# Weight norms for the W1/W2 rescaling moved from ScalarE squares to TensorE Gram products with a VectorE trace

A Trainium2 kernel in raw Bass, reviewed for correctness before it was run.

## The reference

~~~python
import numpy as np
import jax
import jax.numpy as jnp
def _softmax(x, axis=-1):
    return jax.nn.softmax(x, axis=axis)
def _gelu(x):
    return jax.nn.gelu(x, approximate=True)
def _silu(x):
    return jax.nn.silu(x)
def _sigmoid(x):
    return jax.nn.sigmoid(x)
def _layernorm(x, axis=-1, eps=1e-05):
    m = jnp.mean(x, axis=axis, keepdims=True)
    v = jnp.var(x, axis=axis, keepdims=True)
    return (x - m) / jnp.sqrt(v + eps)
def _scatter_add(tgt, idx, src, axis=0):
    return tgt.at[idx].add(src)
def _segment_sum(src, seg, n):
    return jax.ops.segment_sum(src, seg, n)
kernel_name = 'mk_xattn_ffn_d1_seqx_r4_f4103c'
def setup_inputs(seed: int=0):
    np.random.seed(seed)
    _w = jnp.asarray
    def _rec_inputs():
        import jax
        import jax.numpy as jnp
        _rk = jax.random.key(seed)
        x = -7.109e-05 + 0.9999 * jax.random.normal(jax.random.fold_in(_rk, 1), (4, 512, 512), jnp.float32)
        _lenS = 512 - jax.random.randint(jax.random.fold_in(_rk, 7), (4,), 0, max(1, 512 // 4) + 1, jnp.int32)
        _lenS2 = 512 - jax.random.randint(jax.random.fold_in(_rk, 8), (4,), 0, max(1, 512 // 4) + 1, jnp.int32)
        _ctx_512P = jax.random.normal(jax.random.fold_in(_rk, 11), (4, 16, 128), jnp.float32)
        _ctx_512c = jax.random.dirichlet(jax.random.fold_in(_rk, 511), 0.3 * jnp.ones((16,), jnp.float32), (4, 512))
        _ctx_512t = jnp.einsum('bsk,bkd->bsd', _ctx_512c, _ctx_512P)
        _ctx_512t = _ctx_512t * jax.lax.rsqrt(jnp.mean(jnp.square(_ctx_512t)) + 1e-12) * 0.953939
        ctx_512 = 2.81802e-05 + 1.00001 * (_ctx_512t + 0.3 * jax.random.normal(jax.random.fold_in(_rk, 611), (4, 512, 128), jnp.float32))
        return (x, ctx_512)
    x, ctx_512 = _rec_inputs()
    def _L0_xattn_setup():
        import jax, jax.numpy as jnp
        import numpy as np
        EPS = 1e-06
        IMAGE_DIMS = 512
        key = jax.random.key(seed)
        k1, k2, k3 = jax.random.split(key, 3)
        B, I, J, D = (16, 512, 512, 128)
        p = jax.random.normal(k1, (B, I, J), dtype=jnp.float32)
        k_v = jax.random.normal(k2, (B, J, D), dtype=jnp.float32)
        W_k = jax.random.normal(k3, (D, D), dtype=jnp.float32) * (1.0 / np.sqrt(D))
        b_k = jnp.zeros((D,), dtype=jnp.float32)
        ln_gamma = jnp.ones((J,), dtype=jnp.float32)
        ln_beta = jnp.zeros((J,), dtype=jnp.float32)
        return {'p': p, 'k_v': k_v, 'W_k': W_k, 'b_k': b_k, 'ln_gamma': ln_gamma, 'ln_beta': ln_beta}
    _L0_xattn_all = _L0_xattn_setup()
    _L0_xattn_in = {k: v for k, v in _L0_xattn_all.items() if k in ('W_k', 'b_k', 'ln_gamma', 'ln_beta')}
    del _L0_xattn_all
    def _L0_ffn_setup():
        import jax, jax.numpy as jnp
        import numpy as np
        TOP_K = 2
        key = jax.random.key(seed)
        ks = jax.random.split(key, 5)
        B, T, D, E, H = (4, 512, 512, 8, 352)
        s = 1.0 / np.sqrt(D)
        sh = 1.0 / np.sqrt(H)
        return {'x': jax.random.normal(ks[0], (B, T, D), dtype=jnp.float32), 'Wg': jax.random.normal(ks[1], (E, D), dtype=jnp.float32) * s, 'W1': jax.random.normal(ks[2], (E, H, D), dtype=jnp.float32) * s, 'W2': jax.random.normal(ks[3], (E, H, D), dtype=jnp.float32) * s, 'W3': jax.random.normal(ks[4], (E, D, H), dtype=jnp.float32) * sh}
    _L0_ffn_all = _L0_ffn_setup()
    _L0_ffn_in = {k: v for k, v in _L0_ffn_all.items() if k in ('Wg', 'W1', 'W2', 'W3')}
    del _L0_ffn_all
    return {'x': x, 'ctx_512': ctx_512, 'L0_xattn_W_k': _L0_xattn_in['W_k'], 'L0_xattn_b_k': _L0_xattn_in['b_k'], 'L0_xattn_ln_gamma': _L0_xattn_in['ln_gamma'], 'L0_xattn_ln_beta': _L0_xattn_in['ln_beta'], 'L0_ffn_Wg': _L0_ffn_in['Wg'], 'L0_ffn_W1': _L0_ffn_in['W1'], 'L0_ffn_W2': _L0_ffn_in['W2'], 'L0_ffn_W3': _L0_ffn_in['W3']}
def reference(x, ctx_512, L0_xattn_W_k, L0_xattn_b_k, L0_xattn_ln_gamma, L0_xattn_ln_beta, L0_ffn_Wg, L0_ffn_W1, L0_ffn_W2, L0_ffn_W3):
    import jax
    import jax.numpy as jnp
    def _L0_xattn_ref(p, k_v, W_k, b_k, ln_gamma, ln_beta):
        import jax, jax.numpy as jnp
        import numpy as np
        EPS = 1e-06
        IMAGE_DIMS = 512
        kv = k_v @ W_k.T + b_k
        out = jnp.einsum('bij,bjd->bid', p, kv)
        scale = IMAGE_DIMS ** (-0.5)
        sim = jnp.einsum('bid,bjd->bij', out, kv) * scale
        mu = jnp.mean(sim, axis=-1, keepdims=True)
        var = jnp.var(sim, axis=-1, keepdims=True)
        sim = (sim - mu) * jax.lax.rsqrt(var + EPS) * ln_gamma + ln_beta
        attn = jax.nn.softmax(sim, axis=-1)
        return attn
    def _L0_ffn_ref(x, Wg, W1, W2, W3):
        import jax, jax.numpy as jnp
        import numpy as np
        TOP_K = 2
        E = Wg.shape[0]
        scores = jnp.einsum('btd,ed->bte', x, Wg)
        topk_s, topk_i = jax.lax.top_k(scores, TOP_K)
        probs = jax.nn.softmax(topk_s, axis=-1)
        onehot = (topk_i[..., None] == jnp.arange(E)).astype(x.dtype)
        w = jnp.einsum('btk,btke->bte', probs, onehot)
        y = jnp.zeros_like(x)
        for e in range(E):
            h = jax.nn.silu(jnp.einsum('btd,hd->bth', x, W1[e])) * jnp.einsum('btd,hd->bth', x, W2[e])
            y = y + w[..., e:e + 1] * jnp.einsum('bth,dh->btd', h, W3[e])
        return y
    x = x + _L0_xattn_ref(_layernorm(x, axis=-1), ctx_512, L0_xattn_W_k, L0_xattn_b_k, L0_xattn_ln_gamma, L0_xattn_ln_beta)
    x = x + _L0_ffn_ref(_layernorm(x, axis=-1), L0_ffn_Wg, L0_ffn_W1, L0_ffn_W2, L0_ffn_W3)
    return x
_drawn_inputs = setup_inputs
def setup_inputs(seed=0):
    import zlib
    import numpy as np
    out = dict(_drawn_inputs(seed))
    spreads = {'L0_xattn_b_k': (0.0, 2.0),
     'L0_xattn_ln_gamma': (1.0, 0.6),
     'L0_xattn_ln_beta': (0.0, 2.0)}
    factors = {'ctx_512': 2.93, 'L0_xattn_W_k': 5.095}
    for name, (base, spread) in spreads.items():
        noise = np.random.default_rng([zlib.crc32(name.encode()), seed]).standard_normal(out[name].shape)
        drawn = base * np.exp(spread * noise) if base else spread * noise
        out[name] = jnp.asarray(drawn.astype(out[name].dtype))
    for name, factor in factors.items():
        out[name] = (out[name] * factor).astype(out[name].dtype)
    return out
~~~

## The kernel before

This version passed the check below.

Parts that the change does not touch are left out, as marked.

~~~python
from contextlib import ExitStack
import numpy as np
import concourse.bass as bass
from concourse import mybir
ALU = mybir.AluOpType
ACT = mybir.ActivationFunctionType
F32, F16, BF16, I32, U32 = mybir.dt.float32, mybir.dt.float16, mybir.dt.bfloat16, mybir.dt.int32, mybir.dt.uint32
AX = mybir.AxisListType
P = 128
B, N, D = 4, 512, 512
C = 128
E, H = 8, 352
T = B * N
TPB = N // P
G = T // P
DC = D // P
HCH = [(0, 128), (128, 128), (256, 96)]
HC = len(HCH)
TOPK = 2
NT = (TOPK * T + E * (P - 1)) // P
NQ = NT + 1
ROW = D + 4
XEPS, SEPS = 1e-5, 1e-6
NTHR = T // P
W12N, W3N = DC * 2 * H, HC * D
WH = W12N // 2
RING = 4
WARM_GATHER = 28
NSCALE = 2.0 ** 10
WSCALE = 2.0 ** 15
# ... lines 31 to 34 left out
def build(nc, x, xT, ctxT, wkT, bk, gamma, beta, wgT, w12, w3, out):
    ctx = ExitStack()
    with ctx:
        def sb(name, shape, dt=F32):
            return ctx.enter_context(nc.sbuf_tensor(name, shape, dt))
        def sem(name):
            return ctx.enter_context(nc.semaphore(name))
        bank = [ctx.enter_context(nc.psum_tensor(f"bank{i}", [P, 512], F32)) for i in range(8)]
        n_table = nc.dram_tensor("n_table", [T, ROW], F32, kind="Internal").ap()
        Wp = sb("Wp", [P, E * 2 * W12N], F16)
        W3 = sb("W3", [P, E * W3N])
        wst = [W3[:, k * W12N:(k + 1) * W12N] for k in range(RING)]
        stage = sb("stage", [P, 2 * W12N])
        w3p = [stage[:, o:o + W3N].bitcast(F16) for o in (2 * W12N - W3N, DC * N)]
        xT_s = stage[:, 0:DC * N]
        ctx_s = stage[:, DC * N:DC * N + T]
        wjunk = stage[:, DC * N + T:DC * N + T + WH // 2].bitcast(BF16)
        wk_s = sb("wk_s", [P, C])
        bk_s = sb("bk_s", [P, 1])
        wg_s = sb("wg_s", [P, DC, E])
        gam_s = sb("gam_s", [P, N])
        beta_s = sb("beta_s", [P, N])
        x_s = sb("x_s", [P, TPB, D])
        kv_s = sb("kv_s", [P, N])
        kvg_s = sb("kvg_s", [P, N])
        kvj_s = sb("kvj_s", [P, TPB, C])
        G_s = sb("G_s", [P, C])
        oT_s = sb("oT_s", [P, N])
        prod_s = sb("prod_s", [P, N])
        L_s = sb("L_s", [P, 2, N])
        x1_s = sb("x1_s", [P, 2, D])
        n_s = sb("n_s", [P, 2, D])
        nT_s = sb("nT_s", [P, 2, D])
        junk = sb("junk", [P, D])
        ident = sb("ident", [P, P])
        below = sb("below", [P, P], F16)
        ones16 = sb("ones16", [P, P], F16)
        iota = sb("iota", [P, P])
        thr = sb("thr", [P, NTHR])
        tok1 = sb("tok1", [P, G])
        dump1 = sb("dump1", [P, 1])
        half = sb("half", [P, 1])
        inv_d = sb("inv_d", [P, 1])
        eps_x = sb("eps_x", [P, 1])
        spare_v = sb("spare_v", [1, 16])
        spare_a = sb("spare_a", [P, 2])
        spare_p = sb("spare_p", [1, 16])
        ones = sb("ones", [P, P])
        guard = sb("guard", [P, E])
        wsq = sb("wsq", [P, 2, 2])
        wsum = sb("wsum", [P, 2])
        wrs = sb("wrs", [P, 2])
        wrec = sb("wrec", [P, 2])
        wscale = sb("wscale", [P, E])
        winv = sb("winv", [P, E])
        winvh = sb("winvh", [P, E])
        w3sq = sb("w3sq", [P, E])
        w3sum = sb("w3sum", [P, E])
        w3rs = sb("w3rs", [P, E])
        w3sc = sb("w3sc", [P, E])
        w3rec = sb("w3rec", [P, E])
        yinv = sb("yinv", [P, E])
        zero8 = sb("zero8", [P, E])
        ksum = sb("ksum", [P, 1])
        kneg = sb("kneg", [P, 1])
# ... lines 100 to 150 left out
        hid = [x1_s[:, k, 0:H] for k in range(2)]
        hT = [n_s[:, k, 0:HC * P].bitcast(F16).rearrange("p (k c m) -> p k (c m)", k=2, m=P) for k in range(2)]
        ym = [oT_s[:, :], kvj_s[:, :, :].rearrange("p a n -> p (a n)")]
        wm = sb("wm", [P, 2])
        wsel = sb("wsel", [P, 2])
        wmul = sb("wmul", [P, 2])
        s_const = sem("s_const")
        s_key = sem("s_key")
        s_gam = sem("s_gam")
        s_cin = sem("s_cin")
        s_zst = sem("s_zst")
        s_xT = sem("s_xT")
        s_xl = [sem(f"s_xl{i}") for i in range(TPB)]
        s_w = [sem(f"s_wl{i}") for i in range(RING)]
        s_w3 = [sem(f"s_w3_{i}") for i in range(E)]
        s_wq, s_wqp, s_wsum, s_wmax, s_wrs, s_wsc, s_wrec, s_winv = [
            sem(n) for n in ("s_wq", "s_wqp", "s_wsum", "s_wmax", "s_wrs", "s_wsc", "s_wrec", "s_winv")]
        s_hi, s_lo = sem("s_hi"), sem("s_lo")
        s_w3q, s_w3qp, s_w3s, s_w3r, s_w3sc, s_w3rec, s_yinv, s_yt = [
            sem(n) for n in ("s_w3q", "s_w3qp", "s_w3s", "s_w3r", "s_w3sc", "s_w3rec", "s_yinv", "s_yt")]
        s_w3h, s_w3l = sem("s_w3h"), sem("s_w3l")
        s_stx = [sem(f"s_stx{i}") for i in range(2)]
        s_stn = [sem(f"s_stn{i}") for i in range(2)]
        s_wst = sem("s_wst")
        s_zr = sem("s_zr")
        s_ngam = sem("s_ngam")
        s_kvp, s_kv, s_kneg, s_kvc, s_kvjp, s_kvj = [sem(n) for n in ("s_kvp", "s_kv", "s_kneg", "s_kvc", "s_kvjp", "s_kvj")]
        s_Gp, s_G, s_op, s_o, s_ogp, s_prod, s_mp, s_msq, s_kvg = [
            sem(n) for n in ("s_Gp", "s_G", "s_op", "s_o", "s_ogp", "s_prod", "s_mp", "s_msq", "s_kvg")]
        s_dl, s_ed, s_wd, s_w1, s_w2, s_wi = [sem(n) for n in ("s_dl", "s_ed", "s_wd", "s_w1", "s_w2", "s_wi")]
        s_bn, s_mv, s_va, s_al, s_S, s_T, s_L, s_E, s_ei, s_x1 = [
            sem(n) for n in ("s_bn", "s_mv", "s_va", "s_al", "s_S", "s_T", "s_L", "s_E", "s_ei", "s_x1")]
# ... lines 183 to 192 left out
        NCONST = 15
# ... lines 194 to 222 left out
        FIRST, PAIRS = 3, (NT - 2 - 3) // 2
# ... lines 224 to 237 left out
        def _(eng):
# ... lines 239 to 250 left out
            def load_w12(e):
                wait(eng, s_lo, 2 * (e - RING) + 2)
                eng.dma_start(wst[e % RING], w12[e]).then_inc(s_w[e % RING], 16)
            def load_w3(e):
                first = min(E - 1, RING + (e * W3N + W3N - 1) // W12N)
# ... lines 256 to 299 left out
        def _(eng):
            eng.memset(ident[:, :], 0.0).then_inc(s_const, 1)
            eng.memset(below[:, :], 1.0).then_inc(s_const, 1)
            eng.memset(ones[:, :], 1.0).then_inc(s_const, 1)
            eng.memset(half[:, :], -0.5).then_inc(s_const, 1)
            eng.memset(inv_d[:, :], 1.0 / D).then_inc(s_const, 1)
            eng.memset(eps_x[:, :], XEPS).then_inc(s_const, 1)
            eng.memset(guard[:, :], 1e-30).then_inc(s_const, 1)
            eng.wait_ge(s_const, 7)
            eng.affine_select(out=ident[:, :], in_=ident[:, :], compare_op=ALU.not_equal, fill=1.0, base=0,
                              pattern=[[-1, P]], channel_multiplier=1).then_inc(s_const, 1)
            eng.affine_select(out=below[:, :], in_=below[:, :], compare_op=ALU.is_gt, fill=0.0, base=0,
                              pattern=[[1, P]], channel_multiplier=-1).then_inc(s_const, 1)
            eng.memset(ones16[:, :], 1.0).then_inc(s_const, 1)
            eng.memset(zero8[:, :], 0.0).then_inc(s_const, 1)
            for dst, step, n, first, mul in ((iota, 1, P, 0, 0), (thr, P, NTHR, 0, 0), (tok1, P, G, 1, 1), (dump1, 0, 1, T + 1, 1)):
                eng.iota(dst[:, :], [[step, n]], base=first, channel_multiplier=mul,
                         allow_small_or_imprecise_dtypes=True).then_inc(s_const, 1)
            def scale(b, i):
                g, k = g_of(b, i), i % 2
# ... lines 320 to 322 left out
            def norm(b, i):
                g, k = g_of(b, i), i % 2
                eng.wait_ge(s_sq, g + 1)
                eng.tensor_tensor(vd[:, k:k + 1], ssq[:, k:k + 1], inv_d[:, :], ALU.mult).then_inc(s_vd, 1)
                eng.wait_ge(s_vd, g + 1)
                eng.tensor_tensor(vr[:, k:k + 1], vd[:, k:k + 1], eps_x[:, :], ALU.add).then_inc(s_vr, 1)
                eng.wait_ge(s_vr, g + 1)
                wait(eng, s_n, g - 1)
                eng.tensor_tensor(rstd[:, k:k + 1], vr[:, k:k + 1], half[:, :], ALU.pow).then_inc(s_rs, 1)
                hold(eng, 0, (s_rs, g + 1), (s_stn[k], 16 * (b * TPB // 2 + i // 2)), (s_nTp, g - 1))
                eng.tensor_scalar(n_s[:, k, :], x1_s[:, k, :], xneg[:, k:k + 1], rstd[:, k:k + 1], ALU.add, ALU.mult).then_inc(s_n, 1)
            def gamma_keys(b):
                eng.wait_ge(s_kvc, b + 1)
                wait(eng, s_ngam, 2)
                wait(eng, s_S, TPB * b)
                eng.tensor_tensor(kvg_s[:, :], kv_s[:, :], gam_s[:, :], ALU.mult).then_inc(s_kvg, 1)
            def slot(b, i):
                bn_, in_ = lead(b, i)
# ... lines 341 to 343 left out
                if n % 2 == 1 and 0 <= (n - 1) // 2 < E:
                    k = (n - 1) // 2
                    eng.wait_ge(s_wmax, k + 1)
                    wait(eng, s_winv, 2 * (k - 1))
                    eng.tensor_tensor(wrs[:, k % 2:k % 2 + 1], wsum[:, k % 2:k % 2 + 1], half[:, :], ALU.pow).then_inc(s_wrs, 1)
                b1, i1 = lag(b, i, 1)
                if real(b1):
# ... lines 351 to 357 left out
            eng.wait_ge(s_ohq, 1)
            eng.wait_ge(s_const, NCONST)
            eng.tensor_tensor(oh_q.rearrange("p (g k) q -> p g (k q)", k=TOPK), oh_q.rearrange("p (g k) q -> p g (k q)", k=TOPK),
                              tok1[:, :, None].to_broadcast([P, G, TOPK * NQ]), ALU.mult).then_inc(s_rq, 1)
            eng.wait_ge(s_idx, 1)
            for i in range(2):
# ... lines 364 to 378 left out
            def body(j, r):
                gather(j + 1, r)
                t = 2 * j + r - 1
                if exists(t):
                    eng.tensor_copy(scol[:, 1 - r:2 - r], sidx[:, bass.ds(t, 1)]).then_inc(s_scc, 1)
                    hold(eng, 2, (s_scc, t + 1), (s_y, t + 1), (s_sct, 16 * t))
                    eng.indirect_dma_start(out=out, out_offset=bass.IndirectOffsetOnAxis(ap=scol[:, 1 - r:2 - r], axis=0),
                                           in_=ym[1 - r], in_offset=None, compute_op=ALU.add).then_inc(s_sct, 16)
            gather(0, 0)
            gather(0, 1)
            eng.wait_ge(s_w3s, 1)
            eng.tensor_tensor(w3rs[:, :], w3sum[:, :], half[:, 0:1].to_broadcast([P, E]), ALU.pow).then_inc(s_w3r, 1)
            eng.wait_ge(s_idx, 2)
            expert_tiles(eng, body)
        @block.scalar
        def _(eng):
            eng.wait_ge(s_const, 4)
            eng.activation(spare_a[:, 0:1], half[:, :], ACT.Exp)
            def kv_evac(b):
                eng.wait_ge(s_kvp, b + 1)
                wait(eng, s_kvg, b)
                wait(eng, s_kneg, b)
                eng.activation(kv_s[:, :], bank[0][:, :], ACT.Identity, bias=bk_s[:, 0:1], accum_out=ksum[:, 0:1]).then_inc(s_kv, 1)
            def kvj_evac(b):
                eng.wait_ge(s_kvjp, b + 1)
# ... lines 404 to 416 left out
            def slot(b, i):
# ... lines 418 to 423 left out
                if real(b):
# ... lines 425 to 427 left out
                    eng.activation(L_s[:, k, :], L_s[:, k, :], ACT.Exp, scale=-1.0, bias=lmin[:, k:k + 1],
                                   accum_out=esum[:, k:k + 1]).then_inc(s_E, 1)
                bn_, in_ = lead(b, i)
                if real(bn_):
                    scaled(bn_, in_)
                b1, i1 = lag(b, i, 1)
                if real(b1):
                    g, k = g_of(b1, i1), i1 % 2
                    eng.wait_ge(s_xn, g + 1)
                    wait(eng, s_vd, g - 1)
                    wait(eng, s_sq, g)
                    eng.activation(junk[:, :], x1_s[:, k, :], ACT.Square, bias=xneg[:, k:k + 1],
                                   accum_out=ssq[:, k:k + 1]).then_inc(s_sq, 1)
                if i == 2 and real(b + 1):
                    o_evac(b + 1)
                if i == 3 and real(b + 2):
                    kv_evac(b + 2)
                if i == 0 and real(b + 1):
                    kvj_evac(b + 1)
                if real(b3) and i3 == 3:
                    eng.wait_ge(s_dl, b3 + 1)
                    cols = bass.ds(b3 * TPB, TPB)
                    eng.activation(edl[:, cols], dlt[:, cols], ACT.Exp).then_inc(s_ed, 1)
            def squares(k, h):
                eng.wait_ge(s_w[k % RING], 16 * (k // RING + 1))
                wait(eng, s_wqp, k - 1)
                wait(eng, s_wq, 2 * k + h)
                eng.activation(wjunk, wst[k % RING][:, h * WH:(h + 1) * WH], ACT.Square,
                               accum_out=wsq[:, k % 2, h:h + 1]).then_inc(s_wq, 1)
            def weights(n):
                if n // 2 + 1 < E:
                    squares(n // 2 + 1, n % 2)
                k, h = n // 2 - 1, n % 2
                if 0 <= k < E:
                    eng.wait_ge(s_wsc, k + 1)
                    eng.activation(Wp[:, 2 * k * W12N + h * WH:2 * k * W12N + (h + 1) * WH], wst[k % RING][:, h * WH:(h + 1) * WH],
                                   ACT.Copy, scale=wscale[:, k:k + 1]).then_inc(s_hi, 1)
            eng.wait_ge(s_key, 16 * 3)
            kv_evac(0)
            kvj_evac(0)
            o_evac(0)
            squares(0, 0)
            squares(0, 1)
            batches(slot, None, weights)
            for e in range(E):
                eng.wait_ge(s_w3[e], 16)
                wait(eng, s_w3q, e)
                eng.activation(w3junk, W3[:, e * W3N:(e + 1) * W3N], ACT.Square, accum_out=w3sq[:, e:e + 1]).then_inc(s_w3q, 1)
            eng.activation(spare_a[:, 1:2], half[:, :], ACT.Silu)
            def mT_evac(j, r):
                t = 2 * j + r
                if exists(t):
                    eng.wait_ge(s_mTp, t + 1)
                    wait(eng, s_bp, t - 1)
                    eng.activation(nTm[r][:, 0:D], bank[5][:, :], ACT.Copy, scale=NSCALE).then_inc(s_mT, 1)
            def w3_high(t, r, e, c):
                if not exists(t):
                    return
# ... lines 486 to 488 left out
            def tile(j, r):
# ... lines 490 to 506 left out
                if exists(t - 1):
                    eng.wait_ge(s_yp, t)
                    eng.wait_ge(s_wm, t)
                    wait(eng, s_sct, 16 * (t - 2))
                    eng.activation(ym[1 - r], bank[4 if r else 7][:, :], ACT.Copy, scale=wm[:, 1 - r:2 - r]).then_inc(s_y, 1)
            eng.wait_ge(s_et, 1)
            eng.wait_ge(s_tab, 1)
            eng.wait_ge(s_winv, 2 * E)
            mT_evac(0, 0)
            mT_evac(0, 1)
# ... lines 517 to 519 left out
        def _(eng):
            def centre_keys(b):
                eng.wait_ge(s_kv, b + 1)
                eng.tensor_scalar(kneg[:, :], ksum[:, :], -1.0 / N, None, ALU.mult).then_inc(s_kneg, 1)
                eng.wait_ge(s_kneg, b + 1)
                eng.tensor_scalar(kv_s[:, :], kv_s[:, :], kneg[:, 0:1], None, ALU.add).then_inc(s_kvc, 1)
            def gram_copy(b):
                eng.wait_ge(s_Gp, b + 1)
                wait(eng, s_ogp, b)
                eng.tensor_scalar(G_s[:, :], bank[0][:, 0:C], 1.0 / N, None, ALU.mult).then_inc(s_G, 1)
            def square_in(b):
                eng.wait_ge(s_ogp, b + 1)
                eng.wait_ge(s_o, b + 1)
                wait(eng, s_mp, b)
                eng.tensor_tensor(prod_s[:, :], bank[0][:, :], oT_s[:, :], ALU.mult).then_inc(s_prod, 1)
            def mean_square(b):
                eng.wait_ge(s_mp, b + 1)
                eng.tensor_scalar(msq[:, :], bank[1][:, 0:TPB], N * SEPS * XEPS, None, ALU.add).then_inc(s_msq, 1)
            def x_stats(b, i):
                g, k = g_of(b, i), i % 2
# ... lines 540 to 543 left out
            def scale_in(b, i):
# ... lines 545 to 547 left out
                wait(eng, s_al, g - 1)
                eng.tensor_scalar(va[:, k:k + 1], mv[:, k, 1:2], N * SEPS, msq[:, i:i + 1], ALU.mult, ALU.add).then_inc(s_va, 1)
            def router(b):
                cols = bass.ds(b * TPB, TPB)
                eng.wait_ge(s_ti, TPB * (b + 1) + 1)
                eng.tensor_tensor(dlt[:, cols], top[:, :, 1],
                                  top[:, :, 0], ALU.subtract).then_inc(s_dl, 1)
                eng.tensor_copy(wrow[:, cols, 2:4], topi[:, :, 0:2]).then_inc(s_wi, 1)
            def router_weights(b):
                cols = bass.ds(b * TPB, TPB)
                eng.wait_ge(s_ed, b + 1)
                eng.tensor_scalar(wden[:, cols], edl[:, cols], 1.0, None, ALU.add).then_inc(s_wd, 1)
                eng.wait_ge(s_wd, b + 1)
                w1 = wrow[:, cols, 0:1].rearrange("p g a -> p (g a)")
                w2 = wrow[:, cols, 1:2].rearrange("p g a -> p (g a)")
                eng.reciprocal(w1, wden[:, cols]).then_inc(s_w1, 1)
                eng.wait_ge(s_w1, b + 1)
                eng.tensor_tensor(w2, edl[:, cols], w1, ALU.mult).then_inc(s_w2, 1)
            def weight_sums(k):
                eng.wait_ge(s_wqp, k + 1)
                wait(eng, s_wrs, k - 1)
                cols = slice(k % 2, k % 2 + 1)
                eng.tensor_reduce(wsum[:, cols], bank[7][:, E:E + 2], AX.X, ALU.add).then_inc(s_wsum, 1)
                eng.wait_ge(s_wsum, k + 1)
                eng.tensor_tensor(wsum[:, cols], wsum[:, cols], guard[:, 0:1], ALU.max).then_inc(s_wmax, 1)
            def weight_scale(k):
                eng.wait_ge(s_wrs, k + 1)
                r = wrs[:, k % 2:k % 2 + 1]
                eng.tensor_scalar(wscale[:, k:k + 1], r, WSCALE, None, ALU.mult).then_inc(s_wsc, 1)
                eng.tensor_scalar(winvh[:, k:k + 1], r, 2.0 ** 7 / (WSCALE * NSCALE), None, ALU.mult).then_inc(s_winv, 1)
                eng.reciprocal(wrec[:, k % 2:k % 2 + 1], r).then_inc(s_wrec, 1)
                eng.wait_ge(s_wrec, k + 1)
                eng.tensor_scalar(winv[:, k:k + 1], wrec[:, k % 2:k % 2 + 1], 1.0 / (WSCALE * NSCALE), None, ALU.mult).then_inc(s_winv, 1)
            def weights(n):
                if n % 2 == 1 and 0 <= (n - 1) // 2 < E:
                    weight_scale((n - 1) // 2)
                k, h = (n - 3) // 2, (n - 3) % 2
                if 0 <= k < E:
                    eng.wait_ge(s_hi, 2 * k + h + 1)
                    cols = slice(h * WH, (h + 1) * WH)
                    high = Wp[:, 2 * k * W12N:(2 * k + 1) * W12N]
                    low = Wp[:, (2 * k + 1) * W12N:(2 * k + 2) * W12N]
                    eng.scalar_tensor_tensor(low[:, cols], wst[k % RING][:, cols], wscale[:, k:k + 1], high[:, cols],
                                             ALU.mult, ALU.subtract).then_inc(s_lo, 1)
            def slot(b, i):
                if i == 3 and real(b + 1):
# ... lines 594 to 605 left out
                if real(b1):
# ... lines 607 to 613 left out
                    eng.scalar_tensor_tensor(x1_s[:, k, :], L_s[:, k, :], einv[:, k:k + 1], x_s[:, i1, :], ALU.mult, ALU.add,
                                             accum_out=xsum[:, k:k + 1]).then_inc(s_x1, 1)
                    eng.wait_ge(s_x1, g + 1)
                    eng.tensor_scalar(xneg[:, k:k + 1], xsum[:, k:k + 1], -1.0 / D, None, ALU.mult).then_inc(s_xn, 1)
                if i == TPB - 1 and real(bn_):
                    mean_square(bn_)
# ... lines 620 to 627 left out
                if real(b3):
                    g = g_of(b3, i3)
                    eng.wait_ge(s_scp, g + 3)
                    eng.wait_ge(s_ti, g + 1)
                    eng.tensor_copy(sc[:, :], bank[7][:, 0:E]).then_inc(s_sc, 1)
                    hold(eng, 5, (s_sc, g + 2))
                    eng.max(top[:, i3, :], sc[:, :]).then_inc(s_top, 1)
                    hold(eng, 6, (s_top, g + 1))
                    eng.max_index(topi[:, i3, :], top[:, i3, :], sc[:, :]).then_inc(s_ti, 1)
                    if i3 == 3:
                        router(b3)
                        if b < B:
                            router_weights(b3)
                if n % 2 == 0 and 0 <= n // 2 < E:
                    weight_sums(n // 2)
            eng.memset(spare_v[:, 12:13], 0.0).then_inc(s_scp, 1)
            eng.memset(spare_v[:, 13:14], 0.0).then_inc(s_scp, 1)
            eng.memset(spare_v[:, 14:15], 0.0).then_inc(s_sc, 1)
            eng.memset(spare_v[:, 15:16], 0.0).then_inc(s_ti, 1)
            centre_keys(0)
            eng.wait_ge(s_gam, 16 * 2)
            eng.tensor_scalar(gam_s[:, :], gam_s[:, :], -1.0, None, ALU.mult).then_inc(s_ngam, 1)
            eng.tensor_scalar(beta_s[:, :], beta_s[:, :], -1.0, None, ALU.mult).then_inc(s_ngam, 1)
            gram_copy(0)
            batches(slot)
            steps = [0]
            def then(ins):
                steps[0] += 1
                ins.then_inc(s_r, 1)
                eng.wait_ge(s_r, steps[0])
            eng.wait_ge(s_const, NCONST)
            eng.wait_ge(s_wi, B)
            eng.wait_ge(s_op, B)
            eng.tensor_tensor(oh[:, :, :, :], wrow[:, :, 2:4, None].to_broadcast([P, G, TOPK, E]),
                              iota[:, None, None, 0:E].to_broadcast([P, G, TOPK, E]), ALU.is_equal).then_inc(s_oh, 1)
            router_weights(B - 1)
            eng.wait_ge(s_cntp, 1)
            then(eng.tensor_reduce(cnt[:, :], bank[1][:, 0:G * TOPK * E].rearrange("p (c e) -> p e c", e=E), AX.X, ALU.add))
            then(eng.tensor_tensor(cmp_n[:, :, :], cnt[:, :, None].to_broadcast([P, E, NTHR]),
                                   thr[:, None, :].to_broadcast([P, E, NTHR]), ALU.is_gt))
            then(eng.tensor_reduce(ntile[:, :], cmp_n[:, :, :], AX.X, ALU.add))
# ... lines 669 to 684 left out
            eng.tensor_tensor(oh_q, qf[:, :, None].to_broadcast([P, G * TOPK, NQ]),
                              iota[:, None, 0:NQ].to_broadcast([P, G * TOPK, NQ]), ALU.is_equal).then_inc(s_ohq, 1)
            for h in range(2):
                cols = slice(h * G * TOPK // 2, (h + 1) * G * TOPK // 2)
                eng.tensor_tensor(oh_r[:, cols, :], rf[:, cols, None].to_broadcast([P, G * TOPK // 2, P]),
                                  iota[:, None, :].to_broadcast([P, G * TOPK // 2, P]), ALU.is_equal).then_inc(s_ohr, 1)
            then(eng.tensor_tensor(cmp_t, iota[:, 0:NQ, None].to_broadcast([P, NQ, E]),
                                   tend[:, None, :].to_broadcast([P, NQ, E]), ALU.is_ge))
# ... lines 693 to 695 left out
            eng.wait_ge(s_tab, 1)
            eng.tensor_scalar(gidx[:, :], bank[2][:, 0:NQ], -1.0, 0.0, ALU.add, ALU.max).then_inc(s_idx, 1)
            then(eng.tensor_scalar(tfree[:, 0:NQ], bank[2][:, 0:NQ], 0.0, dump1[:, 0:1], ALU.is_equal, ALU.mult))
            eng.scalar_tensor_tensor(sidx[:, :], bank[2][:, 0:NQ], -1.0, tfree[:, 0:NQ], ALU.add, ALU.add).then_inc(s_idx, 1)
            def w3_scale():
                eng.wait_ge(s_w3qp, 1)
                eng.tensor_tensor(w3sum[:, :], bank[4][:, 0:E], guard[:, :], ALU.max).then_inc(s_w3s, 1)
                eng.wait_ge(s_w3r, 1)
                eng.tensor_scalar(w3sc[:, :], w3rs[:, :], WSCALE, None, ALU.mult).then_inc(s_w3sc, 1)
                eng.reciprocal(w3rec[:, :], w3rs[:, :]).then_inc(s_w3rec, 1)
                eng.wait_ge(s_winv, 2 * E)
                eng.scalar_tensor_tensor(yinv[:, :], winv[:, :], 2.0 ** 28, winv[:, :], ALU.mult, ALU.mult).then_inc(s_yt, 1)
                eng.wait_ge(s_yt, 1)
                eng.wait_ge(s_w3rec, 1)
                eng.tensor_tensor(yinv[:, :], yinv[:, :], w3rec[:, :], ALU.mult).then_inc(s_yinv, 1)
            def w3_low(t, r, e, c):
                if not exists(t):
                    return
                eng.wait_ge(s_w3h, HC * t + c + 1)
                eng.scalar_tensor_tensor(w3p[r][:, W3N + c * D:W3N + (c + 1) * D], W3[:, bass.ds(e * W3N + c * D, D)],
                                         w3sc[:, bass.ds(e, 1)], w3p[r][:, c * D:(c + 1) * D], ALU.mult, ALU.subtract).then_inc(s_w3l, 1)
            def low_rows(j, r):
                t = 2 * j + r
# ... lines 719 to 723 left out
            def tile(j, r):
                t = 2 * j + r
                e = None
                if exists(t):
# ... lines 728 to 730 left out
                    eng.tensor_scalar(wsel[:, :], ng[r][:, D + 2:D + 4], ecol[:, bass.ds(t, 1)], yinv[:, bass.ds(e, 1)],
                                      ALU.is_equal, ALU.mult).then_inc(s_ws, 1)
                    hold(eng, 7, (s_ws, t + 1), (s_y, t - 1))
                    eng.tensor_tensor_reduce(wmul[:, :], wsel[:, :], ng[r][:, D:D + 2], 1.0, 0.0, ALU.mult, ALU.add,
# ... lines 735 to 739 left out
                if exists(t):
                    eng.wait_ge(s_a, t + 1)
                    eng.wait_ge(s_bp, t + 1)
                    wait(eng, s_hTp, t - 1)
                    eng.scalar_tensor_tensor(hid[r], bank[2 + r][:, 0:H], winvh[:, bass.ds(e, 1)], act_a[r], ALU.mult, ALU.mult).then_inc(s_h, 1)
                    if not second(j + (1 if r else 0), 1 - r):
                        low_rows(j + (1 if r else 0), 1 - r)
# ... lines 747 to 755 left out
        def _(eng):
# ... lines 757 to 759 left out
            def keys(b):
                wait(eng, s_prod, b)
                eng.matmul(bank[0][:, :], wk_s[:, :], ctx_s[:, bass.ds(b * N, N)], start=True, stop=True).then_inc(s_kvp, 1)
            def turn_keys(b):
                eng.wait_ge(s_kvc, b + 1)
                wait(eng, s_msq, b)
                for c in range(TPB):
                    mm = eng.transpose(bank[1][:, c * C:(c + 1) * C], kv_s[:, c * P:(c + 1) * P], ident[:, :])
                mm.then_inc(s_kvjp, 1)
            def gram(b):
                eng.wait_ge(s_kvj, b + 1)
                eng.wait_ge(s_kv, b + 1)
                for c in range(TPB):
                    mm = eng.matmul(bank[0][:, 0:C], kvj_s[:, c, :], kvj_s[:, c, :], start=(c == 0), stop=(c == TPB - 1))
                mm.then_inc(s_Gp, 1)
            def outs(b):
                eng.wait_ge(s_xT, 16 * (b + 1))
                eng.wait_ge(s_kvj, b + 1)
                for c in range(DC):
                    mm = eng.matmul(bank[1][:, :], kvj_s[:, c, :], xT_s[:, c * N:(c + 1) * N], start=(c == 0), stop=(c == DC - 1))
                mm.then_inc(s_op, 1)
            def gram_outs(b):
                eng.wait_ge(s_G, b + 1)
                eng.wait_ge(s_o, b + 1)
                eng.matmul(bank[0][:, :], G_s[:, :], oT_s[:, :], start=True, stop=True).then_inc(s_ogp, 1)
            def squares(b):
                eng.wait_ge(s_prod, b + 1)
                for i in range(TPB):
                    mm = eng.matmul(bank[1][:, i:i + 1], prod_s[:, i * P:(i + 1) * P], ones[:, 0:1], start=True, stop=True)
                mm.then_inc(s_mp, 1)
            def sims(b, i):
                g = g_of(b, i)
                eng.wait_ge(s_o, b + 1)
                eng.wait_ge(s_kvg, b + 1)
                wait(eng, s_T, g - TPB + 1)
                eng.matmul(bank[2 + i][:, :], oT_s[:, i * P:(i + 1) * P], kvg_s[:, :], start=True, stop=True).then_inc(s_S, 1)
            def turn_n(b, i):
                if real(b):
                    g, k = g_of(b, i), i % 2
                    eng.wait_ge(s_n, g + 1)
                    wait(eng, s_nT, g)
                    for c in range(DC):
                        mm = eng.transpose(bank[6][:, c * P:(c + 1) * P], n_s[:, k, c * P:(c + 1) * P], ident[:, :])
                    mm.then_inc(s_nTp, 1)
            def weight_norms(k, n):
                wait(eng, s_sc, n - 3 if n > 4 else 0)
                eng.wait_ge(s_wq, 2 * k + 2)
                eng.matmul(bank[7][:, E:E + 2], ones[:, :], wsq[:, k % 2, :], start=True, stop=True).then_inc(s_wqp, 1)
            def slot(b, i):
                draining = b >= B
                n = TPB * (b + 1) + i - (TPB - 1)
                if draining:
                    turn_n(*lag(b, i, 2))
                if i == 3 and real(b + 1):
                    squares(b + 1)
                if i == 1 and real(b + 1):
                    gram(b + 1)
                if n % 2 == 0 and 0 <= n // 2 < E:
                    weight_norms(n // 2, n)
                if n % 2 == 1 and 0 <= n // 2 < E:
                    eng.wait_ge(s_wsum, n // 2 + 1)
                b3, i3 = lag(b, i, 3)
                if real(b3):
                    g = g_of(b3, i3)
                    eng.wait_ge(s_nT, g + 1)
                    eng.wait_ge(s_sc, g + 1)
                    for c in range(DC):
                        mm = eng.matmul(bank[7][:, 0:E], nT_s[:, i3 % 2, c * P:(c + 1) * P], wg_s[:, c, :], start=(c == 0), stop=(c == DC - 1))
                    mm.then_inc(s_scp, 1)
                ba, ia = lead(b, i, 2)
                if real(ba) and i != 2:
                    sims(ba, ia)
                if not draining:
                    turn_n(*lag(b, i, 2))
                if i == 1 and real(b + 1):
                    outs(b + 1)
                if i == 2 and real(b + 1):
                    gram_outs(b + 1)
                    sims(ba, ia)
                if i == 3 and real(b + 2):
                    keys(b + 2)
                if i == 0 and real(b + 1):
                    turn_keys(b + 1)
            eng.wait_ge(s_const, NCONST)
            eng.wait_ge(s_key, 16 * 3)
            keys(0)
            turn_keys(0)
            gram(0)
            outs(0)
            gram_outs(0)
            sims(0, 0)
            eng.wait_ge(s_cin, 16 * 2)
            batches(slot)
            eng.wait_ge(s_oh, 1)
            eng.matmul(bank[0][:, 0:G * E], below[:, :], oh[:, :, 0, :], start=True, stop=False)
            for s in range(1, G):
                for k in range(TOPK):
                    eng.matmul(bank[0][:, s * E:G * E], ones16[:, :], oh[:, 0:G - s, k, :], start=False,
                               stop=False, skip_group_check=True)
            eng.matmul(bank[0][:, 0:G * E], below[:, :], oh[:, :, 1, :], start=False, stop=True)
            eng.matmul(bank[1][:, 0:G * TOPK * E], ones16[:, :], oh[:, :, :, :].rearrange("p g k e -> p (g k e)"),
                       start=True, stop=True).then_inc(s_cntp, 1)
            eng.wait_ge(s_rq, 1)
            for c in range(G * TOPK):
                if c % G == 0:
                    eng.wait_ge(s_ohr, c // G + 1)
                mm = eng.matmul(bank[2][:, 0:NQ], oh_r[:, c, :], oh_q[:, c, :], start=(c == 0), stop=(c == G * TOPK - 1))
            mm.then_inc(s_tab, 1)
            warm(oh[:, :, :, :].rearrange("p g k e -> p (g k e)"), WARM_GATHER)
            def turn_rows(j, r):
# ... lines 870 to 875 left out
                for c in range(DC):
                    mm = eng.transpose(bank[5][:, c * P:(c + 1) * P], ng[r][:, c * P:(c + 1) * P], ident[:, :])
                mm.then_inc(s_mTp, 1)
            def up(e, which, r):
                for c in range(DC):
# ... lines 881 to 886 left out
            def tile(j, r):
# ... lines 888 to 893 left out
                if exists(t - 1):
                    eng.wait_ge(s_h, t)
                    wait(eng, s_hl, t - 1)
                    for c, (h0, n) in enumerate(HCH):
                        mm = eng.transpose(bank[6][0:n, c * P:(c + 1) * P], hid[1 - r][:, h0:h0 + n], ident[:, :])
                    mm.then_inc(s_hTp, 1)
                if exists(t):
                    wait(eng, s_h, t - 1)
# ... lines 902 to 904 left out
                if exists(t - 1):
# ... lines 906 to 908 left out
                    for c, (h0, n) in enumerate(HCH):
                        h_high, h_low = [hT[1 - r][0:n, k, c * P:(c + 1) * P] for k in range(2)]
                        w_high, w_low = [w3p[1 - r][0:n, k * W3N + c * D:k * W3N + (c + 1) * D] for k in range(2)]
                        for k, (h_, w_) in enumerate(((h_high, w_high), (h_low, w_high), (h_high, w_low))):
                            mm = eng.matmul(bank[4 if r else 7][:, :], h_, w_, start=(c == 0 and k == 0),
                                            stop=(c == HC - 1 and k == 2))
                    mm.then_inc(s_yp, 1)
            eng.wait_ge(s_et, 1)
            eng.wait_ge(s_lo, 2 * E)
            turn_rows(0, 0)
            turn_rows(0, 1)
            eng.wait_ge(s_w3q, E)
            eng.matmul(bank[4][:, 0:E], ones[:, :], w3sq[:, :], start=True, stop=True).then_inc(s_w3qp, 1)
            expert_tiles(eng, tile)
def kernel(x, ctx_512, L0_xattn_W_k, L0_xattn_b_k, L0_xattn_ln_gamma, L0_xattn_ln_beta, L0_ffn_Wg, L0_ffn_W1, L0_ffn_W2, L0_ffn_W3):
# ... lines 924 to 944 left out
    aps = [nc.dram_tensor(f"in_{k}", v.shape, F32, kind="ExternalInput").ap() for k, v in arrays.items()]
    out = nc.dram_tensor("out_0", [T + P, D], F32, kind="ExternalOutput").ap()
# ... lines 947 to 950 left out
~~~

## The change

The sum of squares that sets each expert's W1/W2 scale was computed by two long ScalarE `Square` passes per expert. The change takes it off ScalarE. TensorE multiplies the bf16 upper halves of the staged fp32 weights by themselves, accumulating one 128x128 Gram block per half expert in the spare columns of PSUM bank 7. VectorE masks the two diagonals with `ident` and sums them, and the existing ones-matmul adds over partitions. The norm only picks a scale that is undone later, so bf16 accuracy is enough.

~~~diff
--- before.py
+++ after.py
@@ -47,9 +47,9 @@
         stage = sb("stage", [P, 2 * W12N])
         w3p = [stage[:, o:o + W3N].bitcast(F16) for o in (2 * W12N - W3N, DC * N)]
         xT_s = stage[:, 0:DC * N]
         ctx_s = stage[:, DC * N:DC * N + T]
-        wjunk = stage[:, DC * N + T:DC * N + T + WH // 2].bitcast(BF16)
+        wjunk = stage[:, DC * N + T:DC * N + T + P].bitcast(BF16).rearrange("p (h m) -> p h m", m=P)
         wk_s = sb("wk_s", [P, C])
         bk_s = sb("bk_s", [P, 1])
         wg_s = sb("wg_s", [P, DC, E])
         gam_s = sb("gam_s", [P, N])
@@ -80,9 +80,9 @@
         spare_a = sb("spare_a", [P, 2])
         spare_p = sb("spare_p", [1, 16])
         ones = sb("ones", [P, P])
         guard = sb("guard", [P, E])
-        wsq = sb("wsq", [P, 2, 2])
+        wsq = sb("wsq", [P, 2])
         wsum = sb("wsum", [P, 2])
         wrs = sb("wrs", [P, 2])
         wrec = sb("wrec", [P, 2])
         wscale = sb("wscale", [P, E])
@@ -162,10 +162,10 @@
         s_xT = sem("s_xT")
         s_xl = [sem(f"s_xl{i}") for i in range(TPB)]
         s_w = [sem(f"s_wl{i}") for i in range(RING)]
         s_w3 = [sem(f"s_w3_{i}") for i in range(E)]
-        s_wq, s_wqp, s_wsum, s_wmax, s_wrs, s_wsc, s_wrec, s_winv = [
-            sem(n) for n in ("s_wq", "s_wqp", "s_wsum", "s_wmax", "s_wrs", "s_wsc", "s_wrec", "s_winv")]
+        s_wg, s_wq, s_wqp, s_wmax, s_wrs, s_wsc, s_wrec, s_winv = [
+            sem(n) for n in ("s_wg", "s_wq", "s_wqp", "s_wmax", "s_wrs", "s_wsc", "s_wrec", "s_winv")]
         s_hi, s_lo = sem("s_hi"), sem("s_lo")
         s_w3q, s_w3qp, s_w3s, s_w3r, s_w3sc, s_w3rec, s_yinv, s_yt = [
             sem(n) for n in ("s_w3q", "s_w3qp", "s_w3s", "s_w3r", "s_w3sc", "s_w3rec", "s_yinv", "s_yt")]
         s_w3h, s_w3l = sem("s_w3h"), sem("s_w3l")
@@ -447,17 +447,9 @@
                 if real(b3) and i3 == 3:
                     eng.wait_ge(s_dl, b3 + 1)
                     cols = bass.ds(b3 * TPB, TPB)
                     eng.activation(edl[:, cols], dlt[:, cols], ACT.Exp).then_inc(s_ed, 1)
-            def squares(k, h):
-                eng.wait_ge(s_w[k % RING], 16 * (k // RING + 1))
-                wait(eng, s_wqp, k - 1)
-                wait(eng, s_wq, 2 * k + h)
-                eng.activation(wjunk, wst[k % RING][:, h * WH:(h + 1) * WH], ACT.Square,
-                               accum_out=wsq[:, k % 2, h:h + 1]).then_inc(s_wq, 1)
             def weights(n):
-                if n // 2 + 1 < E:
-                    squares(n // 2 + 1, n % 2)
                 k, h = n // 2 - 1, n % 2
                 if 0 <= k < E:
                     eng.wait_ge(s_wsc, k + 1)
                     eng.activation(Wp[:, 2 * k * W12N + h * WH:2 * k * W12N + (h + 1) * WH], wst[k % RING][:, h * WH:(h + 1) * WH],
@@ -465,10 +457,8 @@
             eng.wait_ge(s_key, 16 * 3)
             kv_evac(0)
             kvj_evac(0)
             o_evac(0)
-            squares(0, 0)
-            squares(0, 1)
             batches(slot, None, weights)
             for e in range(E):
                 eng.wait_ge(s_w3[e], 16)
                 wait(eng, s_w3q, e)
@@ -562,15 +552,21 @@
                 w2 = wrow[:, cols, 1:2].rearrange("p g a -> p (g a)")
                 eng.reciprocal(w1, wden[:, cols]).then_inc(s_w1, 1)
                 eng.wait_ge(s_w1, b + 1)
                 eng.tensor_tensor(w2, edl[:, cols], w1, ALU.mult).then_inc(s_w2, 1)
+            def weight_squares(k):
+                eng.wait_ge(s_wg, 2 * k + 2)
+                wait(eng, s_wqp, k - 1)
+                wait(eng, s_wq, k)
+                eng.tensor_tensor_reduce(wjunk[:, :, :], bank[7][:, 2 * P:4 * P].rearrange("p (h m) -> p h m", m=P),
+                                         ident[:, None, :].to_broadcast([P, 2, P]), 1.0, 0.0, ALU.mult, ALU.add,
+                                         wsq[:, k % 2:k % 2 + 1]).then_inc(s_wq, 1)
             def weight_sums(k):
                 eng.wait_ge(s_wqp, k + 1)
+                eng.wait_ge(s_wg, min(2 * k + 3, 2 * E))
                 wait(eng, s_wrs, k - 1)
                 cols = slice(k % 2, k % 2 + 1)
-                eng.tensor_reduce(wsum[:, cols], bank[7][:, E:E + 2], AX.X, ALU.add).then_inc(s_wsum, 1)
-                eng.wait_ge(s_wsum, k + 1)
-                eng.tensor_tensor(wsum[:, cols], wsum[:, cols], guard[:, 0:1], ALU.max).then_inc(s_wmax, 1)
+                eng.tensor_tensor(wsum[:, cols], bank[7][:, E:E + 1], guard[:, 0:1], ALU.max).then_inc(s_wmax, 1)
             def weight_scale(k):
                 eng.wait_ge(s_wrs, k + 1)
                 r = wrs[:, k % 2:k % 2 + 1]
                 eng.tensor_scalar(wscale[:, k:k + 1], r, WSCALE, None, ALU.mult).then_inc(s_wsc, 1)
@@ -639,8 +635,10 @@
                         if b < B:
                             router_weights(b3)
                 if n % 2 == 0 and 0 <= n // 2 < E:
                     weight_sums(n // 2)
+                if n % 2 == 1 and 0 < n // 2 + 1 < E:
+                    weight_squares(n // 2 + 1)
             eng.memset(spare_v[:, 12:13], 0.0).then_inc(s_scp, 1)
             eng.memset(spare_v[:, 13:14], 0.0).then_inc(s_scp, 1)
             eng.memset(spare_v[:, 14:15], 0.0).then_inc(s_sc, 1)
             eng.memset(spare_v[:, 15:16], 0.0).then_inc(s_ti, 1)
@@ -648,8 +646,10 @@
             eng.wait_ge(s_gam, 16 * 2)
             eng.tensor_scalar(gam_s[:, :], gam_s[:, :], -1.0, None, ALU.mult).then_inc(s_ngam, 1)
             eng.tensor_scalar(beta_s[:, :], beta_s[:, :], -1.0, None, ALU.mult).then_inc(s_ngam, 1)
             gram_copy(0)
+            eng.wait_ge(s_const, NCONST)
+            weight_squares(0)
             batches(slot)
             steps = [0]
             def then(ins):
                 steps[0] += 1
@@ -802,10 +802,19 @@
                         mm = eng.transpose(bank[6][:, c * P:(c + 1) * P], n_s[:, k, c * P:(c + 1) * P], ident[:, :])
                     mm.then_inc(s_nTp, 1)
             def weight_norms(k, n):
                 wait(eng, s_sc, n - 3 if n > 4 else 0)
-                eng.wait_ge(s_wq, 2 * k + 2)
-                eng.matmul(bank[7][:, E:E + 2], ones[:, :], wsq[:, k % 2, :], start=True, stop=True).then_inc(s_wqp, 1)
+                eng.wait_ge(s_wq, k + 1)
+                eng.matmul(bank[7][:, E:E + 1], ones[:, :], wsq[:, k % 2:k % 2 + 1], start=True, stop=True).then_inc(s_wqp, 1)
+            def weight_gram(k, h):
+                eng.wait_ge(s_w[k % RING], 16 * (k // RING + 1))
+                wait(eng, s_wq, k)
+                pairs = wst[k % RING].bitcast(BF16).rearrange("p (n two) -> p n two", two=2)
+                for c in range(h * WH // P, (h + 1) * WH // P):
+                    cols = pairs[:, c * P:(c + 1) * P, 1]
+                    mm = eng.matmul(bank[7][:, (2 + h) * P:(3 + h) * P], cols, cols, start=(c == h * WH // P),
+                                    stop=(c == (h + 1) * WH // P - 1))
+                mm.then_inc(s_wg, 1)
             def slot(b, i):
                 draining = b >= B
                 n = TPB * (b + 1) + i - (TPB - 1)
                 if draining:
@@ -816,9 +825,12 @@
                     gram(b + 1)
                 if n % 2 == 0 and 0 <= n // 2 < E:
                     weight_norms(n // 2, n)
                 if n % 2 == 1 and 0 <= n // 2 < E:
-                    eng.wait_ge(s_wsum, n // 2 + 1)
+                    eng.wait_ge(s_wmax, n // 2 + 1)
+                if n >= 0 and n // 2 + 1 < E:
+                    wait(eng, s_sc, n - 3 if n > 4 else 0)
+                    weight_gram(n // 2 + 1, n % 2)
                 b3, i3 = lag(b, i, 3)
                 if real(b3):
                     g = g_of(b3, i3)
                     eng.wait_ge(s_nT, g + 1)
@@ -847,8 +859,10 @@
             gram(0)
             outs(0)
             gram_outs(0)
             sims(0, 0)
+            weight_gram(0, 0)
+            weight_gram(0, 1)
             eng.wait_ge(s_cin, 16 * 2)
             batches(slot)
             eng.wait_ge(s_oh, 1)
             eng.matmul(bank[0][:, 0:G * E], below[:, :], oh[:, :, 0, :], start=True, stop=False)
~~~

## The check

The check is the build for the chip, then a run in the instruction-level simulator with its race detector on. The run must end, and the outputs must be finite and agree with the reference within bounds. The ways it can end:

A. it passes
B. a data race: two accesses to the same memory (SBUF, PSUM or DRAM) that nothing orders, a PSUM bank conflict among them
C. a semaphore race: a wait that different increments can meet, or an increment or clear that is not ordered with a wait and can change what the wait sees
D. deadlock or hang: instructions wait on each other for ever, whether the build finds the cycle, the simulator stops, or the run times out
E. NaN or inf turns up in an output or on the way
F. wrong values: finite, but they differ from the reference by more than the check allows
G. a read of memory that was never written or still holds another tile's data, or an access out of bounds
H. the build refuses the kernel: no space, an operand or instruction that the hardware rules do not allow, or a check of the builder such as low-precision accumulation
I. the chip stops the program with an error

## The review, before the run

**Bank 7, the place that deserves the least trust.** Up to the end of `batches`, PE now writes three things there: scores in columns 0:8, the norm in column 8, and Gram blocks in 256:512. DVE reads all three. Slot `n` starts at 0 for (b=-1, i=3). Scores for tile g fall in slot g+4.

- Even slot n=2k, PE: `weight_norms(k)`, `weight_gram(k+1, 0)`, then scores. DVE's `weight_sums(k)` waits for `s_wqp` k+1 and for `s_wg` at `min(2 * k + 3, 2 * E)`, which is exactly the Gram half issued in that slot. From slot 4 the earlier `sc` copy has also waited for the scores. PE's next write, in slot 2k+1, follows `eng.wait_ge(s_wmax, n // 2 + 1)`. This includes n=15, where no Gram remains.
- Odd slot n=2k-1, PE: `weight_gram(k, 1)`, then scores. `weight_squares(k)` waits for `s_wg` 2k+2. PE's next write is `weight_norms(k)`, held by `s_wq` k+1.
- The `sc` copy in slot n raises `s_sc` to n-2 (one memset plus g+1). PE's first bank-7 write in slot n+1 waits for (n+1)-3 = n-2. The new `wait(eng, s_sc, n - 3 if n > 4 else 0)` supplies this for odd slots.
- Start: grams (0,0) and (0,1) give `s_wg`=2, `weight_squares(0)` gives `s_wq`=1, and `weight_norms(0)` waits for 1.
- End: gram (7,1) in slot 13 gives 16. `weight_sums(7)` waits for min(17,16)=16.

No PE write and DVE read of the bank is left unordered.

**Accumulation groups.** Each 11-matmul group is contiguous on PE, so no other `start=True` lands inside one. The Trainium skill's PSUM page says a first matmul clears written bits across the bank but leaves data. A finished Gram half or norm therefore survives a later scores start. The earlier version already read column E after a scores start, and it passed.

**Weight ring.** PE now waits for `s_w[k % RING]`. ACT and DVE reads follow transitively through `s_wg`, `s_wq`, `s_wqp`, `s_wmax`, `s_wrs`, `s_wsc` and `s_hi`. Ring and W3 reloads wait for `s_lo`, at the end of that chain, so PE's reads are finished.

**Deadlock.** Gram (k,0) runs in slot 2k-2. For k≥4 its load needs `s_lo` from DVE slot 2k-4, two slots earlier. Before `batches`, DVE waits for grams issued after `sims(0, 0)`. What those PE steps need from DVE (`centre_keys`, the gamma negation, `gram_copy`) precedes that wait. The router slots (n=7, 11) put `router_weights` before `weight_squares`; that waits for ACT's `s_ed` from the same slot, not for PE's next slot. The load order on the sync queue is hidden and is the remaining doubt: PE now needs each expert in mid-slot, where ACT needed it at slot end.

**Small buffers.** `wsq[:, k % 2]` is reused after `s_wqp` k-1, so norm k-2 has been read. `wjunk` is rewritten after `s_wq` k. `wsum` is reused after `s_wrs` k-1. `wjunk` occupies stage 4096:4224, inside the old range and inside `w3p[0]`; ACT reaches that use only after `s_winv` 2E. DVE waits for all 15 constants before reading `ident`. No visible use of `s_wsum` remains.

**Shapes and operand rules.** WH=1408=11·128, so the chunks tile exactly. `[:, :, 1]` takes the upper half of each little-endian fp32, at a 2-byte offset that the Trainium skill's SBUF page allows for bf16. The column step of 2 is small. 128 fp32 words bitcast to 256 bf16 match the [P,2,128] operands. The reduce has one PSUM input and an fp32 accumulator. Its elementwise output is bf16 and its pattern has two free dimensions, so a builder check is possible.

**Numerics.** Truncation lowers the sum by under about one percent. `wscale`, `winv`, `winvh` and `yinv` all derive from the same r: hidden carries r²·2⁷, the W3 product adds w3rs·2¹⁵, and `yinv` removes 2²²·r²·w3rs. Scaled weights stay around 50, far from fp16 overflow.

Chances: A 83, B 4, C 1, D 4, E 1, F 1, G 1, H 5, I 0.

Forecast: A

## The result

The version passed the check. It also gave the right result on a Trainium2 chip.

## An earlier try

An earlier version of this change deadlocked:

~~~text
DeadlockException: Deadlock detected!
simulate(): machine quiescent with 7 timeline(s) still parked — deadlock:
  core 0 I-1481: parked on SemWait { wait: SyncWait { sync_type: semaphore, id: 150, ant_name: Some("s_kv"), wait_mode: sem_ge_imm, wait_value: Some(3), wait_reg: None }, receive_overhead_ns: 7 }
  core 0 I-1483: parked on DeviceAcquire { device: Engine { engine: DVE, component: WAIT_STAGE }, role: OTHER, parts: DeviceParts { mask: 65535, mode: 0 } }
  core 0 I-1485: parked on DeviceAcquire { device: Engine { engine: DVE, component: WAIT_STAGE }, role: OTHER, parts: DeviceParts { mask: 65535, mode: 0 } }
  core 0 I-261: parked on SemWait { wait: SyncWait { sync_type: semaphore, id: 172, ant_name: Some("s_va"), wait_mode: sem_ge_imm, wait_value: Some(6), wait_reg: None }, receive_overhead_ns: 8 }
  core 0 I-2667: parked on SemWait { wait: SyncWait { sync_type: semaphore, id: 189, ant_name: Some("s_sc"), wait_mode: sem_ge_imm, wait_value: Some(2), wait_reg: None }, receive_overhead_ns: 12 }
[cut]
~~~

From that version to this one:

~~~diff
--- before.py
+++ after.py
@@ -822,19 +822,19 @@
                 if i == 3 and real(b + 1):
                     squares(b + 1)
                 if i == 1 and real(b + 1):
                     gram(b + 1)
                 if n % 2 == 0 and 0 <= n // 2 < E:
                     weight_norms(n // 2, n)
                 if n % 2 == 1 and 0 <= n // 2 < E:
                     eng.wait_ge(s_wmax, n // 2 + 1)
                 if n >= 0 and n // 2 + 1 < E:
-                    wait(eng, s_sc, n - 2 if n > 2 else 0)
+                    wait(eng, s_sc, n - 3 if n > 4 else 0)
                     weight_gram(n // 2 + 1, n % 2)
                 b3, i3 = lag(b, i, 3)
                 if real(b3):
                     g = g_of(b3, i3)
                     eng.wait_ge(s_nT, g + 1)
                     eng.wait_ge(s_sc, g + 1)
                     for c in range(DC):
                         mm = eng.matmul(bank[7][:, 0:E], nT_s[:, i3 % 2, c * P:(c + 1) * P], wg_s[:, c, :], start=(c == 0), stop=(c == DC - 1))
                     mm.then_inc(s_scp, 1)
~~~

## Which parts matter

Each of these was run through the same check:

- the change without its part at lines 451 to 470 (from `def squares(k, h):`) of the kernel before: was refused by the build ("IndexError: too many indices for AP: access pattern is 2-dimensional, but 3 were indexed /   line 971, in kernel: build(nc, *aps, out) /   line 393, in build: @block.scalar")

## Why

**The `s_sc` wait in front of the Gram products.** The earlier try decides this place. Slot numbers follow `n = TPB * (b + 1) + i - (TPB - 1)`, and scores for tile g fall in slot g+4. One memset starts `s_sc` at 1, and the `sc` copy of slot n brings it to n-2.

In PE's slot body the waiter stands first: the wait on `s_sc`, then `weight_gram`. The score matmul, which raises `s_scp`, comes below it. DVE's copy waits on `eng.wait_ge(s_scp, g + 3)` and only then raises `s_sc`. With `n - 2 if n > 2 else 0`, slot 3 asks for 1, which the memset supplies. Slot 4 asks for 2, which needs the copy of tile 0, which needs the score matmul that PE has not reached. PE was waiting on its own later instruction. The log shows a wait parked on `s_sc` with value 2, as this count predicts. It also shows a wait on `s_kv` for 3. That fits `keys(2)` standing at the end of the same PE slot, though part of DVE's slot is left out.

The present `n - 3 if n > 4 else 0` asks slot n for the copy of slot n-1. From slot 5 on it asks for the same count as the scores' own `eng.wait_ge(s_sc, g + 1)`, which still stands below the Gram products. As printed it repeats an order that other waits already give (not run without it): in an even slot `weight_norms` makes the same wait first, and in an odd slot PE has already waited for `s_wmax`, which DVE raises below its score copy of the slot before.

**DVE reading bank 7 while PE goes on.** In slots 0 and 2 there are no scores, so the only wait shown that keeps `weight_sums` off the running Gram half is `eng.wait_ge(s_wg, min(2 * k + 3, 2 * E))`. For k=0 it waits for 3, the half issued in that slot. Without it the read in slot 2 could meet the matmuls in one bank (not run). Without the `min`, k=7 would wait for 17 while eight experts give only 16 increments, and DVE would stop there (not run). PE's next write waits for `s_wmax` after an even slot and for `eng.wait_ge(s_wq, k + 1)` in `weight_norms` after an odd one.

**Shared accumulation state.** Every eleven-matmul Gram group is contiguous on PE. A later `start=True` in the bank clears written bits and leaves data, as the Trainium skill's PSUM page states, so finished Gram halves and norms survive until DVE reads them. Splitting a group around the score matmul would make its next product overwrite the partial sum (not run).

**Staged weights.** PE now takes the DMA wait, `eng.wait_ge(s_w[k % RING], 16 * (k // RING + 1))`. ACT's and DVE's reads follow through `s_wg`, `s_wq`, `s_wqp`, `s_wmax`, `s_wrs` and `s_wsc`. The ring reloads in `load_w12` wait on `s_lo`, at the end of that chain.

**Numerics.** `pairs[:, c * P:(c + 1) * P, 1]` takes the upper half of each fp32. Index 0 would read mantissa bits as bf16, with arbitrary exponents (not run). `wscale`, `winv`, `winvh` and `yinv` come from the same `wrs`, so a modest error in the norm cancels.

**The part left out.** Keeping the ScalarE squares was refused with an IndexError, because they index `wsq` with three subscripts and it now has two dimensions. This shows that the removal and the new buffer shape belong together. It says nothing about ordering.

**Not settled.** Because the scale is undone later, matching outputs are weak evidence that each norm is accurate. No run removed the `s_wg`, `s_wmax` or `s_wq` waits one at a time, and the order of the weight loads is partly left out.

## On a chip

The race detector covers PSUM bank conflicts, but a simulator pass leaves open whether its model holds for bank 7 at real timing, where a collision can corrupt reads near the edge of an overlap even without an error. It also leaves open how the chip reads the bf16 upper halves at a 2-byte offset and a step of two. The version gave the right result on a Trainium2 chip, so neither showed as a fault there, though a slightly wrong norm would cancel out of the result.

## The review in hindsight

The forecast was right. The deciding step was the slot-by-slot account of bank 7, above all "The `sc` copy in slot n raises `s_sc` to n-2" together with "PE's first bank-7 write in slot n+1 waits for (n+1)-3 = n-2". That count proves the order and also shows that the wait is met by the previous slot. The `min(17,16)=16` step closed the end of the loop.

One real gap remains. The deadlock paragraph never takes up the `s_sc` wait, although it stands above the score matmul of its own slot. One more on the threshold makes PE wait for itself, and the earlier try failed exactly there. The review's own count contains the answer, but it was used only to show ordering. The doubt it kept instead, the load order on the sync queue, rested on code that is left out.

The check of scales was sound: it traced `wscale`, `winv`, `winvh` and `yinv` back to one r. It did not add that this cancellation makes the output a weak test of the new norm.

## What to carry to other kernels

When work moves to another engine and a wait is placed above it, count which trip's increment meets that wait and whether that increment depends on something the same engine issues lower in the same trip. One unit in the threshold separated a working version here from a deadlock. When several producers share a PSUM bank, list each write and read slot by slot, including the first slots where a usual guard is absent and the last where a count stops growing.
